# A change to a kernel

A Trainium2 kernel in raw Bass. Each change is traced through the code before it is run; then its result is given, and at the end why.

## The inputs

From the reference program:

~~~python
kernel_name = 'mk_vit_tower_cls_d1_tok_img1024_r4_7c8c5a'
~~~

The reference program's inputs, by name, type and shape:

~~~text
x: float32 [8, 64, 256, 4]
cls_tok: float32 [1, 1, 256]
L0_tok_Wq_w: float32 [64, 64]
L0_tok_Wq_b: float32 [64]
L0_tok_Wk_w: float32 [64, 64]
L0_tok_Wk_b: float32 [64]
L0_tok_Wv_w: float32 [64, 64]
L0_tok_Wv_b: float32 [64]
L0_tok_w_bias: float32 [256, 256]
L0_tok_out_w: float32 [256, 256]
L0_tok_out_b: float32 [256]
L0_tok_ln_g: float32 [256]
L0_tok_ln_b: float32 [256]
L0_tok_local_mask: bool [256, 256]
L0_attn_Wq: float32 [256, 256]
L0_attn_Wk: float32 [256, 256]
L0_attn_Wv: float32 [256, 256]
L0_attn_Wb: float32 [16, 256]
L0_attn_Wo: float32 [256, 256]
L0_attn_conv_q: float32 [256, 4]
L0_attn_conv_k: float32 [256, 4]
L0_attn_conv_v: float32 [256, 4]
L0_attn_o_norm_w: float32 [16]
L0_ffn_Wg: float32 [8, 256]
L0_ffn_W1: float32 [8, 512, 256]
L0_ffn_W2: float32 [8, 512, 256]
L0_ffn_W3: float32 [8, 256, 512]
~~~

## The kernel

This version passes the check below. Parts that the changes do not touch are left out, as marked.

~~~python
from contextlib import ExitStack
import concourse.bass as bass
from concourse import mybir
F32 = mybir.dt.float32
I32 = mybir.dt.int32
U32 = mybir.dt.uint32
BF16 = mybir.dt.bfloat16
U8 = mybir.dt.uint8
ALU = mybir.AluOpType
ACT = mybir.ActivationFunctionType
AX = mybir.AxisListType.X
ds = bass.ds
P = 128
B, F, L, H, D = 8, 64, 256, 4, 64
C = H * F
T = L + 1
NH, HD = 16, C // 16
TAPS = 4
RING = 16
PART = RING // 2
E, FF, TOPK = 8, 512, 2
CJ = C // P
FJ = FF // P
TT = L // P
NTILE = B * TT + 1
# ... lines 26 to 28 left out
ROW = C + 2
REGION = B * T + P
EPS_LN = 1e-5
# ... lines 32 to 34 left out
class Steps:
    def __init__(self, eng, sem):
        self.eng, self.sem, self.base, self.n = eng, sem, 0, 0
    def mark(self, ins):
        ins.then_inc(self.sem, 1)
        self.n += 1
        return self.base + self.n
    def link(self, ins):
        self.eng.wait_ge(self.sem, self.mark(ins))
# ... lines 44 to 56 left out
def vit_block(nc, x_ch, x_tok, cls_tok, tWq, tWk, tWv, tbq, tbk, tbv, w_bias, mask, out_w, out_b, ln_g, ln_b,
              aWq, aWk, aWv, aWb, aWo, conv_q, conv_k, conv_v, o_norm, Wg, W1, W2, W3, out):
    with ExitStack() as ctx:
        def sb(name, shape, dt=F32):
            return ctx.enter_context(nc.sbuf_tensor(name, shape, dt))
        def sem(name):
            return ctx.enter_context(nc.semaphore(name))
        expert_in = nc.dram_tensor("expert_in", [E * REGION, ROW], F32).ap()
        pair_out = nc.dram_tensor("pair_out", [TOPK * (NTILE * P + 1), C], F32).ap()
        ident = sb("ident", [P, P])
        ones = sb("ones", [P, P])
        before = sb("before", [P, P])
        bdq = sb("bdq", [P, P])
        bdkv = sb("bdkv", [P, 2, P])
        neg_bq = sb("neg_bq", [P, 1])
        kv_bias = sb("kv_bias", [P, 2, 2, D])
        ew = sb("ew", [P, 2, L])
        wmask8 = sb("wmask8", [P, 2, L], U8)
        wmask = sb("wmask", [P, 2, L])
# ... lines 76 to 78 left out
        lnb = sb("lnb", [P, C])
# ... lines 80 to 89 left out
        x1T = big[:, 0:CJ * B * T].rearrange("p (j b t) -> p j b t", j=CJ, b=B)
        squares = big[:, 0:HD * T].rearrange("p (d t) -> p d t", d=HD)
        nbk = squares
        x2 = big[:, :].rearrange("p (n c) -> p n c", c=ROW)
# ... lines 94 to 121 left out
        xtok = lent(0, [2, TT, C])
        kvb = lent(1024, [2, CJ, L])
        ekv = lent(2048, [2, 2, 2, C])
# ... lines 125 to 127 left out
        hs = lent(6144, [TT, C])
        x1 = lent(6656, [2, TT, C])
        x1c = lent(7680, [C])
        pre = cut(0, [3, T + TAPS - 1])
# ... lines 132 to 135 left out
        squares_q = cut(0, [HD, T])
        vL = cut(WORK - HD * T, [HD, T])
        qS = cut(0, [RING, HD, HD])
        prod = cut(4096, [2, HD, HD + 1])
        outer = cut(4640, [HD, HD])
        S = cut(4896, [HD, HD])
        u = cut(5152, [HD])
        pairs = wqkv[:, 0:2, :, :].rearrange("p w j (m d) -> p (w j m d)", d=HD)[:, 0:PART * HD * 8].rearrange(
            "p (t m d) -> p t m d", t=PART, m=HD)
        fours = wqkv[:, 2, :, :].rearrange("p j c -> p (j c)").rearrange("p (t m d) -> p t m d", t=PART, m=HD)
        eights = outw[:, 0, :].rearrange("p (t m d) -> p t m d", t=PART, m=HD)
# ... lines 147 to 151 left out
        xsT = cut(4612, [2, C])
# ... lines 153 to 155 left out
        ys = cut(7684, [2, C])
        got = cut(0, [NTILE, TOPK, C])
        stats = sb("stats", [P, 2, 2, 6])
        mv = sb("mv", [P, 2, TT, 2])
# ... lines 160 to 165 stand in the diff
        top = sb("top", [P, NTILE, 8])
        topi = sb("topi", [P, NTILE, 8], U32)
        topf = sb("topf", [P, NTILE, TOPK])
        iota_e = sb("iota_e", [P, E])
        iota_t = sb("iota_t", [P, NT])
        hot = sb("hot", [P, TOPK, NTILE, E])
# ... lines 172 to 175 left out
        token2 = sb("token2", [P, NTILE])
# ... lines 177 to 183 left out
        slot = sb("slot", [P, TOPK, NTILE], U32)
        zslot = sb("zslot", [P, E], I32)
        gate = sb("gate", [P, TOPK, NTILE])
        gexp = sb("gexp", [P, NTILE])
# ... lines 188 to 198 left out
        kvp = [ps[:, n, :].rearrange("p (j c) -> p j c", j=CJ) for n in range(2)]
        qp = ps[:, 2, :].rearrange("p (j l) -> p j l", j=CJ)
        ndp = [ps[:, 3 + n, :].rearrange("p (w l) -> p w l", w=2) for n in range(2)]
# ... lines 202 to 207 stand in the diff
        ld_down = sem("ld_down")
        zslot_ready = sem("zslot_ready")
        zeroed = sem("zeroed")
        near_step = sem("near_step")
        near_ready = sem("near_ready")
# ... lines 213 to 218 left out
        ew_ready = sem("ew_ready")
        wm_ready = sem("wm_ready")
# ... lines 221 to 233 left out
        x1T_ready = sem("x1T_ready")
        c_ready = sem("c_ready")
        qkv_ready = sem("qkv_ready")
        taken = sem("taken")
        pad_ready = sem("pad_ready")
# ... lines 239 to 247 left out
        var_ready = sem("var_ready")
        rstd_ready = sem("rstd_ready")
# ... lines 250 to 252 left out
        scan_step = sem("scan_step")
# ... lines 254 to 282 left out
        ht_ready = sem("ht_ready")
        hidT_ready = sem("hidT_ready")
        y2_ready = sem("y2_ready")
# ... lines 286 to 312 stand in the diff
        for n, (w, c) in enumerate(((aWk, conv_k), (aWq, conv_q), (aWv, conv_v))):
            attn_loads += [(wqkv[:, n, :, :], w.rearrange("(a p) t -> p a t", p=P)),
# ... lines 315 to 321 stand in the diff
                          (w2[:, e, :, :], W2[e].rearrange("(a p) f -> p a f", p=P))]
        N_FFN = 16 * len(ffn_loads)
        def ge(eng, s, v):
            if not (isinstance(v, int) and v <= 0):
                eng.wait_ge(s, v)
        def apart(eng, s, v):
            if not isinstance(v, int):
                v = eng.to_reg(v)
                eng.wait_ge(ld_small, N_SMALL)
# ... lines 331 to 333 left out
        def _(sp):
            def load_x(b):
                sp.dma_start(xT[:, b.slot, :, :], x_ch[ds(b.n, 1), :, :].rearrange("o (a p) l -> p (o a) l", p=P)
                             ).then_inc(x_loaded[b.slot], 16)
# ... lines 338 to 348 stand in the diff
            def reload_x(b):
                ge(sp, q_ready, b.n - 1)
                ge(sp, h_taken, b.n - 1)
                load_x(b)
            reload_x(fixed(2))
            for b in range(B):
                if b + 3 < B:
                    reload_x(fixed(b + 3))
                for n in range(6):
                    if n == 3:
                        sp.wait_ge(taken, 7 * b + 7)
                        sp.dma_start(betaL[b * NH:(b + 1) * NH, :], bet[0:NH, b % 2, :]).then_inc(brelay[b % 2], 16)
                    w, m = n // 2, n % 2
                    at = b * NH + m * (P // HD)
                    dst = vL[at:at + P // HD, :, :] if w == 2 else kq[at:at + P // HD, w, :, :]
                    sp.wait_ge(act_ready, 6 * b + n + 1)
                    sp.dma_start(dst, act_[:, n % 3, :]).then_inc(relay[n % 3], 16)
            for dst, src in ffn_loads:
                sp.dma_start(dst, src).then_inc(ld_ffn, 16)
            for b in range(B):
                if b == 0:
                    sp.wait_ge(o_ready, 1)
                if b >= 2:
                    sp.wait_ge(p_ready, b - 1)
                    sp.wait_ge(oc_ready, b - 1)
                for m in range(CJ):
                    at = b * NH + m * (P // HD)
                    sp.dma_start(oT[:, b % 2, m, :], kq[at:at + P // HD, 1, :, :]).then_inc(oT_loaded[b % 2], 16)
            for s in range(2):
                sp.wait_ge(oT_loaded[s], 32 * (B // 2))
            for e in range(E):
                sp.dma_start(w3[:, e, :, :], W3[e].rearrange("(a p) c -> p a c", p=P)).then_inc(ld_down, 16)
            sp.wait_ge(pool_const, 10)
            sp.wait_ge(zslot_ready, 1)
            for e in range(E):
                row = sp.value_load(zslot[0:1, e:e + 1], min_val=0, max_val=E * REGION - P)
                sp.dma_start(expert_in[ds(row, P), :], zero_rows).then_inc(zeroed, 16)
            sp.wait_ge(etab_ready, 1)
            sp.wait_ge(zeroed, 16 * E)
            sp.wait_ge(scattered, 16 * TOPK * NTILE)
            def load_tile(j):
                row = sp.value_load(row_i[0:1, ds(j.n, 1)], min_val=0, max_val=E * REGION - P)
                sp.dma_start(xs[:, j.slot, :], expert_in[ds(row, P), :]).then_inc(xs_loaded[j.slot], 16)
            load_tile(fixed(0))
            load_tile(fixed(1))
            with sp.Fori(0, (NT - 2) // 2) as i:
                for j in pair(i)[:2]:
                    sp.wait_ge(xst_ready, j.n - 1)
                    sp.wait_ge(pair_ready, j.n - 1)
                    load_tile(j)
            for s in range(2):
                sp.wait_ge(ys_stored[s], 16 * (NT // 2))
            flat = pair_out[:, :].rearrange("(t k) c -> t (k c)", k=TOPK)
            for b in range(B):
                at = 1 + TT * P * b
                sp.dma_start(got[:, TT * b:TT * (b + 1), :, :].rearrange("p n k c -> p n (k c)"),
                             flat[at:at + TT * P, :].rearrange("(n p) c -> p n c", p=P)).then_inc(got_loaded[b], 16)
# ... lines 406 to 412 stand in the diff
                else:
                    sp.dma_start(out[:, 0, :], h[0:B, NTILE - 1, :]).then_inc(stored, 16)
            sp.wait_ge(stored, 16 * (B + 1))
        @block.gpsimd
        def _(pool):
# ... lines 418 to 420 left out
            nc.gpsimd.memset(eps_ln[:, :], EPS_LN).then_inc(pool_const, 1)
            nc.gpsimd.memset(ones[:, :], 1.0).then_inc(pool_const, 1)
            st.link(nc.gpsimd.memset(ident[:, :], 0.0))
            nc.gpsimd.affine_select(out=ident[:, :], in_=ident[:, :], compare_op=ALU.not_equal, fill=1.0,
# ... lines 425 to 434 left out
            st.link(nc.gpsimd.iota(token2[:, :], pattern=[[TOPK * P, NTILE]], base=TOPK, channel_multiplier=TOPK,
# ... lines 436 to 439 left out
            def newton(y, v, t, ready):
                st.link(nc.gpsimd.tensor_tensor(t, y, y, ALU.mult))
                step = st.mark(nc.gpsimd.tensor_tensor(t, v, t, ALU.mult))
                apart(pool, pool_step, step)
                st.link(nc.gpsimd.tensor_scalar(t, t, -0.5, 1.5, ALU.mult, ALU.add))
                nc.gpsimd.tensor_tensor(y, y, t, ALU.mult).then_inc(ready, 1)
            def rsqrt(number, n=TT, rows=P):
                v, y, t = newv[0:rows, 0:n], rstd[0:rows, 0, 0:n], newt[0:rows, 0:n]
                apart(pool, var_ready, number + 1)
                step = st.mark(nc.gpsimd.tensor_scalar(v, mv[0:rows, 0, 0:n, 1], EPS_LN, None, ALU.add))
                apart(pool, pool_step, step)
                st.link(nc.gpsimd.tensor_scalar(y.bitcast(I32), v.bitcast(I32), -0.5, float(SEED), ALU.mult, ALU.add))
                for k in range(3):
                    st.link(nc.gpsimd.tensor_tensor(t, y, y, ALU.mult))
                    step = st.mark(nc.gpsimd.tensor_tensor(t, v, t, ALU.mult))
                    apart(pool, pool_step, step)
                    st.link(nc.gpsimd.tensor_scalar(t, t, -0.5, 1.5, ALU.mult, ALU.add))
                    last = nc.gpsimd.tensor_tensor(y, y, t, ALU.mult)
                    if k < 2:
                        st.link(last)
                last.then_inc(rstd_ready, 1)
            def mix(b):
                pool.wait_ge(x_loaded[b.slot], 32 * b.half + 32)
                nc.gpsimd.tensor_tensor(xtok[:, b.slot, :, :], xtok[:, b.slot, :, :],
                                        outb[:, :].unsqueeze(1).to_broadcast([P, TT, C]),
                                        ALU.add).then_inc(xb_ready, 1)
                for lt in range(2):
                    pool.wait_ge(ek_ready, 2 * b.n + (lt + 1))
                    nc.gpsimd.tensor_tensor(
                        ekv[:, b.slot, lt, 0, :].rearrange("p (j c) -> p j c", j=CJ),
                        ekv[:, b.slot, lt, 1, :].rearrange("p (j c) -> p j c", j=CJ),
                        kvb[:, lt, :, P:2 * P], ALU.mult).then_inc(ekv_ready, 1)
            def turn(b, prev):
                if b is not None:
                    mix(b)
# ... lines 475 to 482 stand in the diff
                turn(fixed(n), fixed(n - 1))
            base, per = st.n, st.n - start_of
            with pool.Fori(0, (B - PEEL) // 2) as i:
# ... lines 486 to 492 left out
            newton(root[:, :], sumsq[:, :], roott[:, :], root_ready)
            G = nc.gpsimd.tensor_tensor
            def read_S(t, n):
                apart(pool, scan_step, 8 * t + 8)
                q_t = kq[:, 1, :, ds(t, 1)].rearrange("p d o -> p (o d)")
                G(qS[:, n % RING, :, :], S, q_t.unsqueeze(1).to_broadcast([P, HD, HD]), ALU.mult).then_inc(q_read, 1)
            def sum_piece(t, n):
# ... lines 500 to 507 left out
                if k < 4:
                    x, y = slice(at + 2 * k, at + 2 * k + 2), slice(2 * k, 2 * k + 2)
                    last = G(pairs[:, y], qS[:, x, :, 0:8], qS[:, x, :, 8:16], ALU.add)
                elif k < 6:
                    y = slice(4 * k - 16, 4 * k - 12)
                    last = G(fours[:, y], pairs[:, y, :, 0:4], pairs[:, y, :, 4:8], ALU.add)
                elif k == 6:
                    last = G(eights, fours[:, :, :, 0:2], fours[:, :, :, 2:4], ALU.add)
                else:
                    o = kq[:, 1, :, ds(t - (2 * PART - 1), PART)].rearrange("p m t -> p t m")
                    last = G(o, eights[:, :, :, 0], eights[:, :, :, 1], ALU.add)
# ... lines 519 to 526 left out
                    read_S(i * RING + (n + RING), n)
                    sum_piece(i * RING + (n + RING), n)
            read_S(T - 1, 0)
            pool.wait_ge(root_near, 2)
# ... lines 531 to 549 stand in the diff
                        rows = P if n < NTILE - 1 else B
                        for k in range(TOPK):
                            nc.gpsimd.indirect_dma_start(
                                out=expert_in, out_offset=bass.IndirectOffsetOnAxis(ap=slot[0:rows, k, n:n + 1], axis=0),
                                in_=x2[0:rows, n, :], in_offset=None).then_inc(scattered, 16)
# ... lines 555 to 559 left out
                    in_=ys[:, j.slot, :], in_offset=None).then_inc(ys_stored[j.slot], 16)
            results_out(fixed(0))
            results_out(fixed(1))
# ... lines 563 to 568 stand in the diff
                act.wait_ge(norm_step, n + 1)
# ... lines 570 to 582 stand in the diff
                    ge(act, nd_ready, 2 * b.n - 2)
                    nc.scalar.activation(ekv[:, b.slot, lt, 1, :].rearrange("p (j c) -> p j c", j=CJ),
                                         kvb[:, lt, :, 0:P], ACT.Exp).then_inc(ek_ready, 1)
                act.wait_ge(q_ready, b.n + 1)
                ge(act, y_ready, b.n)
                nc.scalar.activation(eq[:, :, :], qp, ACT.Exp, bias=neg_bq[:, 0:1], scale=-1.0).then_inc(eq_ready, 1)
            def mix_back(b):
                act.wait_ge(tr_ready, b.n + 1)
                nc.scalar.copy(x1T[:, :, ds(b.n, 1), 1:T].rearrange("p j o t -> p j (o t)"), trp
                               ).then_inc(x1T_ready, 1)
            def unit_in(b, n):
# ... lines 594 to 597 left out
                nc.scalar.copy(pre[:, n % 3, TAPS - 1:], bank)
                ge(act, act_ready, 6 * b.n + (n - 2))
                nc.scalar.mul(conv[:, n % 3, :], bank, taps[:, w, m, 3:4]).then_inc(taken, 1)
# ... lines 601 to 604 left out
            def beta_out(b):
                act.wait_ge(qkv_ready, 7 * b.n + 7)
                ge(act, brelay[b.slot], 16 * b.half)
                nc.scalar.copy(bet[0:NH, b.slot, :], ps[0:NH, 6 + b.slot, 0:T]).then_inc(taken, 1)
            def turn(b, prev, old):
                if old is not None:
                    for n in range(3):
                        unit_in(old, n)
                if b is not None:
                    mix_front(b)
                if old is not None:
# ... lines 616 to 620 left out
                    for n in range(3, 6):
                        unit_out(old, n)
                if prev is not None:
# ... lines 624 to 629 stand in the diff
            with act.Fori(0, (B - PEEL) // 2) as i:
                older, prev, one, two = around(i)
                turn(one, prev, older)
# ... lines 633 to 640 left out
            nc.scalar.activation(betaL[:, :], betaL[:, :], ACT.Exp, scale=-1.0).then_inc(beta_exp, 1)
# ... lines 642 to 646 left out
            def put_v(t, n):
                ge(act, scan_step, 8 * t - 12 if n >= 2 else 0)
                nc.scalar.activation(prod[:, n % 2, :, HD:HD + 1], vL[:, :, ds(t, 1)], ACT.Copy,
# ... lines 650 to 663 left out
            def near_rsqrt(b):
                rows, w = (P, TT) if b < B else (B, 1)
                act.wait_ge(var_ready, 2 * B + 2 + b)
                y = rstd[0:rows, b % 2, 0:w]
                nc.scalar.activation(y, mv[0:rows, b % 2, 0:w, 1], ACT.Ln, bias=eps_ln[0:rows, 0:1]
                                     ).then_inc(near_step, 1)
                act.wait_ge(near_step, b + 1)
                nc.scalar.activation(y, y, ACT.Exp, scale=-0.5).then_inc(near_ready, 1)
            near_rsqrt(0)
            for n in range(B + 1):
# ... lines 674 to 679 left out
                nc.scalar.copy(x2T[:, :, 0:w, 0:rows],
# ... lines 681 to 683 left out
            nc.scalar.activation(gexp[:, :], gexp[:, :], ACT.Exp).then_inc(ge_ready, 1)
            def transposed_in(j):
                act.wait_ge(xst_ready, j.n + 1)
                ge(act, gt_ready, j.n - 1)
                nc.scalar.copy(xsT[:, j.slot, :], ps[:, 4, 0:C]).then_inc(xsT_ready, 1)
# ... lines 689 to 692 left out
            def transposed_hidden(j):
                act.wait_ge(ht_ready, j.n + 1)
                ge(act, y2_ready, j.n - 1)
                nc.scalar.copy(hidT[:, j.slot, :], ps[:, 5, :]).then_inc(hidT_ready, 1)
            def result(j):
                act.wait_ge(y2_ready, j.n + 1)
                ge(act, ys_stored[j.slot], 16 * j.half)
                nc.scalar.copy(ys[:, j.slot, :], ps[:, 6, 0:C]).then_inc(ys_ready, 1)
            def turn(j, last, coming):
                silu(j)
                if last is not None:
                    transposed_hidden(last)
                if coming is not None:
                    transposed_in(coming)
                if last is not None:
# ... lines 708 to 714 left out
                for k in range(1, 5):
                    turn(tiles[k], tiles[k - 1], tiles[k + 1])
            for n in range(NT - 4, NT):
# ... lines 718 to 723 stand in the diff
            V = nc.vector
            def variance(src, n, rows=P, s=0):
                for t in range(n):
                    last = st.mark(V.bn_stats(stats[0:rows, 0, t, :], src(t)))
                apart(dve, dve_step, last)
                for t in range(n):
                    last = V.bn_aggr(mv[0:rows, s, t, :], stats[0:rows, 0, t, :])
                    if t < n - 1:
# ... lines 732 to 750 stand in the diff
                    ge(dve, ekv_ready, 2 * b.n + (lt - 1))
                    V.tensor_tensor(kvb[:, lt, :, :], kvp[lt],
                                    kv_bias[:, :, :, :].rearrange("p w r d -> p (w r d)").unsqueeze(1)
                                    .to_broadcast([P, CJ, 2 * P]), ALU.add).then_inc(kvb_ready, 1)
            def mixed(b):
                dve.wait_ge(eq_ready, b.n + 1)
                ge(dve, h_ready, b.n - 1)
                for j in range(CJ):
                    dve.wait_ge(nd_ready, 2 * b.n + (j + 1))
                    last = st.mark(V.scalar_tensor_tensor(out=den1[:, j, :], in0=eq[:, j, :], scalar=1.0,
                                                          in1=ndp[j][:, 1, :], op0=ALU.add, op1=ALU.mult))
                dve.wait_ge(dve_step, last)
                st.link(V.reciprocal(den1[:, :, :], den1[:, :, :]))
                for j in range(CJ):
                    last = V.tensor_tensor(yT[:, b.slot, j, :], ndp[j][:, 0, :], den1[:, j, :], ALU.mult)
                    if j == 0:
                        st.mark(last)
                last.then_inc(y_ready, 1)
            def first_variance(b):
                dve.wait_ge(h_ready, b.n + 1)
                dve.wait_ge(xb_ready, b.n + 1)
                V.tensor_tensor(hs[:, :, :], outp, xtok[:, b.slot, :, :], ALU.add).then_inc(h_taken, 1)
                dve.wait_ge(h_taken, b.n + 1)
                variance(lambda t: hs[:, t, :], TT)
            def h_tile(b, t):
                return h[:, ds(2 * b.n + t, 1), :].rearrange("p o c -> p (o c)")
            def first_norm(b):
                st.link(normed(2 * b.n + 1, lambda t: hs[:, t, :], lambda t: hs[:, t, :], TT))
                st.link(V.tensor_tensor(hs[:, :, :], hs[:, :, :], lng[:, :].unsqueeze(1).to_broadcast([P, TT, C]),
                                        ALU.mult))
                ht = h[:, ds(2 * b.n, TT), :]
                step = st.mark(V.tensor_tensor(ht, hs[:, :, :], lnb[:, :].unsqueeze(1).to_broadcast([P, TT, C]),
                                               ALU.add))
                apart(dve, dve_step, step)
                variance(lambda t: h_tile(b, t), TT)
            def second_norm(b):
                ge(dve, tr_ready, b.n - 1)
                normed(2 * b.n + 2, lambda t: x1[:, b.slot, t, :], lambda t: h_tile(b, t), TT).then_inc(x1_ready, 1)
            def convolve(b, half):
                units = range(3 * half, 3 * half + 3)
                steps = {}
                for k in (2, 1, 0):
                    for n in units:
                        if k == 2:
                            dve.wait_ge(taken, 7 * b.n + (n + 1))
                        else:
                            dve.wait_ge(dve_step, steps[n])
                        c = conv[:, n % 3, :]
                        last = V.scalar_tensor_tensor(out=c, in0=pre[:, n % 3, k:T + k],
                                                      scalar=taps[:, n // 2, n % 2, k:k + 1],
                                                      in1=c, op0=ALU.mult, op1=ALU.add)
                        if k:
                            steps[n] = st.mark(last)
                        else:
                            last.then_inc(conv_ready, 1)
            def turn(b, prev, old):
                if prev is not None:
                    mixed(prev)
                if b is not None:
                    keys_values(b)
                if prev is not None:
                    first_variance(prev)
                if old is not None:
                    convolve(old, 0)
                if prev is not None:
                    first_norm(prev)
                if old is not None:
                    convolve(old, 1)
# ... lines 819 to 824 stand in the diff
                start_of = st.n
                turn(fixed(n), fixed(n - 1), fixed(n - 2))
            base, per = st.n, st.n - start_of
# ... lines 828 to 836 left out
            st.link(V.tensor_scalar(betaL[:, :], betaL[:, :], 1.0, None, ALU.add))
            V.reciprocal(betaL[:, :], betaL[:, :]).then_inc(beta_ready, 1)
            dve.wait_ge(beta_ready, 1)
            st.link(V.tensor_scalar(nbeta[:, :], betaL[:, :], -1.0, None, ALU.mult))
            dve.wait_ge(sq_ready, 1)
            V.tensor_reduce(sumsq[:, :], squares.rearrange("p d t -> p t d"), AX, ALU.add).then_inc(sum_ready, 1)
# ... lines 843 to 845 left out
            st.link(V.tensor_reduce(eps_q[:, :], squares_q.rearrange("p d t -> p t d"), AX, ALU.add))
            st.link(V.tensor_scalar(eps_q[:, :], eps_q[:, :], EPS * EPS, EPS * HD, ALU.max, ALU.mult))
            dve.wait_ge(root_ready, 1)
            st.link(V.tensor_tensor(nbeta[:, :], nbeta[:, :], root[:, :], ALU.mult))
            step = st.mark(V.tensor_tensor(nbk, kq[:, 0, :, :], nbeta[:, :].unsqueeze(1).to_broadcast([P, HD, T]),
                                           ALU.mult))
            dve.wait_ge(dve_step, step)
            st.link(V.tensor_tensor(kq[:, 0, :, :], kq[:, 0, :, :], root[:, :].unsqueeze(1).to_broadcast([P, HD, T]),
# ... lines 854 to 868 stand in the diff
                    dve.wait_ge(scan_step, 8 * t + (i + 1))
# ... lines 870 to 877 stand in the diff
                    dve.wait_ge(scan_step, 8 * t + (i + 5))
                    V.tensor_tensor(S[:, m, :], S[:, m, :], outer[:, m, :], ALU.add).then_inc(scan_step, 1)
            step(0, 0, True)
# ... lines 881 to 883 left out
            for t, n in ((T - 1 - PART, PART), (T - 1, 1)):
                dve.wait_ge(q_read, t + n)
                last = V.tensor_reduce(kq[:, 1, :, t:t + n].rearrange("p m t -> p t m"),
                                       qS[:, t % RING:t % RING + n, :, :], AX, ALU.add).then_inc(o_done, 1)
            dve.wait_ge(o_sq, 2)
            st.link(V.tensor_reduce(sumsq[:, :], squares.rearrange("p d t -> p t d"), AX, ALU.add))
            V.scalar_tensor_tensor(out=sumsq[:, :], in0=sumsq[:, :], scalar=1.0 / HD, in1=eps_q[:, :],
                                   op0=ALU.mult, op1=ALU.add).then_inc(norm_step, 1)
            dve.wait_ge(root_ready, 2)
            V.tensor_tensor(kq[:, 1, :, :], kq[:, 1, :, :], root[:, :].unsqueeze(1).to_broadcast([P, HD, T]),
                            ALU.mult).then_inc(o_ready, 1)
            V.tensor_scalar(wo[:, :, :], wo[:, :, :], onw[:, 0:1], None, ALU.mult).then_inc(wo_ready, 1)
            def residual(b):
                rows, w = (P, TT) if b < B else (B, 1)
                dve.wait_ge(p_ready, b + 1)
                acc = ps[:, b % 2, :].rearrange("p (t c) -> p t c", t=TT)
# ... lines 900 to 908 stand in the diff
                tiles = slice(2 * b, 2 * b + w)
                dve.wait_ge(sc_ready, b + 1)
                V.tensor_copy(scores[0:rows, tiles, :],
                              ps[0:rows, 4 + b % 2, 0:w * E].rearrange("p (t e) -> p t e", t=w)).then_inc(sc_taken, 1)
                dve.wait_ge(sc_taken, b + 1)
                for n in range(2 * b, 2 * b + w):
                    last = st.mark(V.max(top[0:rows, n, :], scores[0:rows, n, :]))
                dve.wait_ge(dve_step, last)
                for n in range(2 * b, 2 * b + w):
                    last = st.mark(V.max_index(topi[0:rows, n, :], top[0:rows, n, :], scores[0:rows, n, :]))
                dve.wait_ge(dve_step, last)
                st.link(V.tensor_copy(topf[0:rows, tiles, :], topi[0:rows, tiles, 0:TOPK]))
                for k in range(TOPK):
                    last = st.mark(V.tensor_tensor(hot[0:rows, k, tiles, :],
                                                   topf[0:rows, tiles, k:k + 1].to_broadcast([rows, w, E]),
                                                   iota_e[0:rows, :].unsqueeze(1).to_broadcast([rows, w, E]),
                                                   ALU.is_equal))
                st.mark(V.tensor_copy(x2[0:rows, tiles, C + 1], topf[0:rows, tiles, 0]))
                if b == B:
                    last = st.mark(V.memset(hots[:, b % 2, 0:w, :], 0.0))
                dve.wait_ge(dve_step, last)
                V.tensor_tensor(hots[0:rows, b % 2, 0:w, :], hot[0:rows, 0, tiles, :], hot[0:rows, 1, tiles, :],
                                ALU.add).then_inc(hot_ready, 1)
            def slots(b):
                rows, w = (P, TT) if b < B else (B, 1)
                tiles = slice(2 * b, 2 * b + w)
                bank = ps[:, 6 + b % 2, 0:(TT + 1) * E].rearrange("p (t e) -> p t e", e=E)
                dve.wait_ge(rank_ready, b + 1)
                V.tensor_tensor(place[:, 0:w, :], bank[:, 0:w, :],
                                tot[:, b, :].unsqueeze(1).to_broadcast([P, w, E]), ALU.add).then_inc(place_ready, 1)
                V.tensor_tensor(tot[:, b + 1, :], tot[:, b, :], bank[:, TT, :], ALU.add).then_inc(place_ready, 1)
                dve.wait_ge(place_ready, 2 * b + 2)
                last = st.mark(V.tensor_tensor(pick[0:rows, :, 0:w, :], hot[0:rows, :, tiles, :],
                                               place[0:rows, 0:w, :].unsqueeze(1).to_broadcast([rows, TOPK, w, E]),
                                               ALU.mult))
                dve.wait_ge(dve_step, last)
                st.link(V.tensor_reduce(slotf[0:rows, :, 0:w], pick[0:rows, :, 0:w, :], AX, ALU.add))
                V.tensor_copy(slot[0:rows, :, tiles], slotf[0:rows, :, 0:w]).then_inc(slot_ready, 1)
            V.memset(top[:, NTILE - 1, :], 0.0)
# ... lines 948 to 967 left out
            for e in range(E):
                st.link(V.tensor_tensor(start[:, e + 1:e + 2], start[:, e:e + 1], ntile_f[:, e:e + 1], ALU.add))
            def by_tile(v):
                return v.unsqueeze(1).to_broadcast([P, NT, E])
            tiles = iota_t[:, :].unsqueeze(2).to_broadcast([P, NT, E])
            step = st.mark(V.tensor_tensor(cmp[:, :, :], tiles, by_tile(start[:, 0:E]), ALU.is_ge))
            st.mark(V.tensor_tensor(tile_row[:, :, :], tiles, by_tile(start[:, 0:E]), ALU.subtract))
            dve.wait_ge(dve_step, step)
            st.mark(V.tensor_reduce(etab_f[:, :], cmp[:, :, :], AX, ALU.add))
            st.mark(V.tensor_tensor(sel[:, :, 0:E - 1], cmp[:, :, 0:E - 1], cmp[:, :, 1:E], ALU.subtract))
            st.link(V.tensor_copy(sel[:, :, E - 1], cmp[:, :, E - 1]))
            st.link(V.scalar_tensor_tensor(out=tile_row[:, :, :], in0=tile_row[:, :, :], scalar=float(P),
                                           in1=by_tile(count[:, :]), op0=ALU.mult, op1=ALU.min))
            st.link(V.tensor_tensor(tile_row[:, :, :], tile_row[:, :, :], by_tile(region[:, :]), ALU.add))
            st.link(V.tensor_tensor(tile_row[:, :, :], tile_row[:, :, :], sel[:, :, :], ALU.mult))
            st.mark(V.tensor_reduce(row_f[:, :], tile_row[:, :, :], AX, ALU.add))
            st.link(V.tensor_scalar(etab_f[:, :], etab_f[:, :], -1.0, None, ALU.add))
            st.mark(V.tensor_copy(row_i[:, :], row_f[:, :]))
# ... lines 986 to 988 left out
            st.link(V.tensor_scalar(gate[:, 0, :], gexp[:, :], 1.0, None, ALU.add))
            st.link(V.reciprocal(gate[:, 0, :], gate[:, 0, :]))
            st.link(V.tensor_tensor(gate[:, 1, :], gexp[:, :], gate[:, 0, :], ALU.mult))
            def pairs_of(j):
                dve.wait_ge(xs_loaded[j.slot], 16 * j.half + 16)
                V.tensor_tensor(other[:, j.slot:j.slot + 1], xs[:, j.slot, C + 1:C + 2], etab_f[:, ds(j.n, 1)],
# ... lines 995 to 997 left out
                V.tensor_tensor(pair_id[:, j.slot:j.slot + 1], other[:, j.slot:j.slot + 1],
                                xs[:, j.slot, C:C + 1], ALU.add).then_inc(pair_ready, 1)
            def gated(j):
# ... lines 1001 to 1004 left out
                V.tensor_tensor(hid[:, j.slot, :], sil, ps[:, 2 + j.slot, :], ALU.mult).then_inc(hid_ready, 1)
# ... lines 1006 to 1008 left out
                for j in pair(i)[:2]:
                    gated(j)
            for b in range(B + 1):
# ... lines 1012 to 1037 stand in the diff
                    ge(pe, kvb_ready, 2 * b.n + (lt - 1))
                    for j in range(CJ):
                        last = mm(kvp[lt][:, j, :], xT[:, b.slot, j, lt * P:(lt + 1) * P],
                                  bdkv[:, :, :].rearrange("p w c -> p (w c)"), start=True, stop=True)
# ... lines 1042 to 1046 left out
            def sums(b):
                pe.wait_ge(ekv_ready, 2 * b.n + 2)
                ge(pe, y_ready, b.n)
                for j in range(CJ):
                    for w in range(2):
                        for s in range(2):
                            last = mm(ndp[j][:, w, :], ekv[:, b.slot, s, w, j * P:(j + 1) * P], ew[:, s, :],
                                      start=(s == 0), stop=(s == 1))
                    last.then_inc(nd_ready, 1)
            def project(b):
                pe.wait_ge(y_ready, b.n + 1)
                ge(pe, x1T_ready, b.n + 1)
# ... lines 1059 to 1063 left out
            def turn_x1(b):
                pe.wait_ge(x1_ready, b.n + 1)
                for t in range(TT):
                    for j in range(CJ):
                        last = nc.tensor.transpose(trp[:, j, t * P:(t + 1) * P], x1[:, b.slot, t, j * P:(j + 1) * P],
                                                   ident[:, :])
                last.then_inc(tr_ready, 1)
            def proj(b, units):
                rhs = [x1T[:, j, ds(b.n, 1), :].rearrange("p o t -> p (o t)") for j in range(CJ)]
# ... lines 1073 to 1082 left out
            def turn(b, prev, old, coming):
                if old is not None:
                    pe.wait_ge(x1T_ready, old.n + 2)
                    proj(old, range(0, 3))
                if prev is not None:
                    project(prev)
                if b is not None:
                    if isinstance(b.n, int) and b.n == 0:
                        pe.wait_ge(ew_ready, 1)
                    sums(b)
                if old is not None:
                    proj(old, range(3, 7))
                if coming is not None:
# ... lines 1096 to 1103 stand in the diff
                turn(fixed(n), fixed(n - 1), fixed(n - 2), fixed(n + 1) if n < PEEL - 1 else None)
            with pe.Fori(0, (B - PEEL) // 2) as i:
                older, prev, one, two = around(i)
# ... lines 1107 to 1111 left out
            def attn_out(b):
# ... lines 1113 to 1118 left out
                for t in range(w):
                    for m in range(CJ):
                        lhsT = oT[:, b % 2, m, 1 + t * P:1 + (t + 1) * P] if b < B else oTc[:, m, :]
                        last = mm(ps[0:rows, b % 2, t * C:(t + 1) * C], lhsT, wo[:, m, :],
                                  start=(m == 0), stop=(m == CJ - 1))
                last.then_inc(p_ready, 1)
            def score(b):
# ... lines 1126 to 1128 left out
                for t in range(w):
                    for j in range(CJ):
                        last = nc.tensor.transpose(
                            ps[:, 2 + b % 2, :].rearrange("p (j t r) -> p j t r", j=CJ, t=TT)[:, j, t, 0:rows],
                            x2[0:rows, 2 * b + t, j * P:(j + 1) * P], ident[0:rows, 0:rows])
# ... lines 1134 to 1163 left out
            pe.wait_ge(ld_ffn, N_FFN)
# ... lines 1165 to 1256 left out
~~~

## The check

Each version is built for the chip and then run in the instruction-level simulator with its race detector on. The run must end, and the outputs must be finite and agree with the reference within bounds. A version can fail by a data race, a semaphore race, a deadlock, NaN or inf, wrong values, a read of memory that it has not written, or a refusal by the build. The simulator fills memory that was never written with NaN and refuses most reads of bytes that still belong to an earlier tile.

## Change 1, to the kernel above

~~~diff
--- before.py
+++ after.py
@@ -160,6 +160,8 @@
         rstd = sb("rstd", [P, 2, TT])
         newv = sb("newv", [P, TT])
         newt = sb("newt", [P, TT])
+        var_eps = sb("var_eps", [P, 2, TT])
+        refined = sb("refined", [P, 2, TT])
         eps_ln = sb("eps_ln", [P, 1])
         cst = sb("cst", [P, 10])
         scores = sb("scores", [P, NTILE, E])
@@ -202,6 +204,7 @@
         outp = ps[:, 5, :].rearrange("p (t c) -> p t c", t=TT)
         trp = ps[:, 5, :].rearrange("p (j t) -> p j t", j=CJ)
         clp = ps[:, 7, 0:CJ * B].rearrange("p (j b) -> p j b", j=CJ)
+        ld_first = sem("ld_first")
         ld_small = sem("ld_small")
         ld_attn = sem("ld_attn")
         ld_ffn = sem("ld_ffn")
@@ -286,27 +289,29 @@
         ys_ready = sem("ys_ready")
         ys_stored = [sem(f"ys_stored{s}") for s in range(2)]
         got_loaded = [sem(f"got_loaded{n}") for n in range(B + 1)]
-        fin_ready = sem("fin_ready")
+        share_ready = sem("share_ready")
+        half_ready = sem("half_ready")
+        fin_ready = [sem(f"fin_ready{s}") for s in range(2)]
         stored = sem("stored")
         dve_step = sem("dve_step")
         act_step = sem("act_step")
         pool_step = sem("pool_step")
-        N_SMALL, N_ATTN, N_FFN = 0, 0, 0
         small_loads = [
             (bdq[0:F, 0:D], tWq), (bdq[F:P, D:P], tWq),
             (bdkv[0:F, 0, 0:D], tWk), (bdkv[F:P, 0, D:P], tWk),
             (bdkv[0:F, 1, 0:D], tWv), (bdkv[F:P, 1, D:P], tWv)]
+        first_loads = small_loads + [
+            (neg_bq[0:D, :], tbq), (neg_bq[D:P, :], tbq),
+            (h[0:B, NTILE - 1, :], cls_tok.partition_broadcast(B))]
+        for r in range(2):
+            first_loads += [(kv_bias[:, 0, r, :], tbk.partition_broadcast(P)),
+                            (kv_bias[:, 1, r, :], tbv.partition_broadcast(P))]
         plain_loads = [
-            (neg_bq[0:D, :], tbq), (neg_bq[D:P, :], tbq),
             (ew[:, :, :], w_bias.rearrange("(a p) t -> p a t", p=P)),
             (wmask8[:, :, :], mask.rearrange("(a p) t -> p a t", p=P)),
             (outw[:, :, :], out_w.rearrange("(a p) t -> p a t", p=P)),
             (outb[:, :], out_b.partition_broadcast(P)), (lng[:, :], ln_g.partition_broadcast(P)),
-            (lnb[:, :], ln_b.partition_broadcast(P)),
-            (h[0:B, NTILE - 1, :], cls_tok.partition_broadcast(B))]
-        for r in range(2):
-            plain_loads += [(kv_bias[:, 0, r, :], tbk.partition_broadcast(P)),
-                            (kv_bias[:, 1, r, :], tbv.partition_broadcast(P))]
+            (lnb[:, :], ln_b.partition_broadcast(P))]
         attn_loads = [(wb[:, :, :], aWb.rearrange("(a p) t -> p a t", p=P)),
                       (wo[:, :, :], aWo.rearrange("(a p) t -> p a t", p=P)),
                       (wg[:, :, :], Wg.rearrange("(a p) t -> p a t", p=P))]
@@ -315,7 +320,7 @@
                            (taps[:, n, :, :], c.rearrange("(a p) t -> p a t", p=P))]
         for r in range(P // HD):
             attn_loads.append((onw[r * HD:(r + 1) * HD, :], o_norm))
-        N_SMALL, N_ATTN = 16 * (len(small_loads) + len(plain_loads)), 16 * len(attn_loads)
+        N_FIRST, N_SMALL, N_ATTN = 16 * len(first_loads), 16 * len(plain_loads), 16 * len(attn_loads)
         ffn_loads = []
         for e in range(E):
             ffn_loads += [(w1[:, e, :, :], W1[e].rearrange("(a p) f -> p a f", p=P)),
@@ -338,11 +343,9 @@
                 sp.dma_start(xtok[:, b.slot, :, :], x_tok[ds(b.n, 1), :, :].rearrange("o (a p) c -> p (o a) c", p=P)
                              ).then_inc(x_loaded[b.slot], 16)
             load_x(fixed(0))
-            for dst, src in plain_loads:
-                sp.dma_start(dst, src).then_inc(ld_small, 16)
             sp.wait_ge(blocks0, 2)
-            for dst, src in small_loads:
-                sp.dma_start(dst, src).then_inc(ld_small, 16)
+            for dst, src in first_loads:
+                sp.dma_start(dst, src).then_inc(ld_first, 16)
             load_x(fixed(1))
             for dst, src in attn_loads:
                 sp.dma_start(dst, src).then_inc(ld_attn, 16)
@@ -406,7 +409,7 @@
             sp.dma_start(got[0:B, NTILE - 1, :, :].rearrange("p k c -> p (k c)"),
                          flat[1 + TT * P * B:1 + TT * P * B + B, :]).then_inc(got_loaded[B], 16)
             for b in range(B + 1):
-                sp.wait_ge(fin_ready, b + 1)
+                sp.wait_ge(fin_ready[b % 2], b // 2 + 1)
                 if b < B:
                     sp.dma_start(out[b, 1:T, :].rearrange("(n p) c -> p n c", p=P),
                                  h[:, TT * b:TT * (b + 1), :]).then_inc(stored, 16)
@@ -475,8 +478,8 @@
                 if prev is not None:
                     rsqrt(2 * prev.n + 1)
                     rsqrt(2 * prev.n + 2)
+            rsqrt(0, 1, B)
             pool.wait_ge(ld_small, N_SMALL)
-            rsqrt(0, 1, B)
             turn(fixed(0), None)
             for n in range(1, PEEL):
                 start_of = st.n
@@ -531,19 +534,10 @@
             newton(root[:, :], sumsq[:, :], roott[:, :], root_ready)
             st.link(nc.gpsimd.tensor_copy(x2[:, :, C], token2[:, :]))
             nc.gpsimd.memset(zero_rows, 0.0).then_inc(pool_const, 1)
-            def refine(b):
-                rows, w = (P, TT) if b < B else (B, 1)
-                v = newv[0:rows, 0:w]
-                pool.wait_ge(var_ready, 2 * B + 2 + b)
-                st.link(nc.gpsimd.tensor_scalar(v, mv[0:rows, b % 2, 0:w, 1], EPS_LN, None, ALU.add))
-                pool.wait_ge(near_ready, b + 1)
-                newton(rstd[0:rows, b % 2, 0:w], v, newt[0:rows, 0:w], rstd_ready)
             for b in range(B + 4):
                 if b < B:
                     pool.wait_ge(oT_loaded[b % 2], 32 * (b // 2 + 1))
                     nc.gpsimd.tensor_copy(oTc[:, :, b], oT[:, b % 2, :, 0]).then_inc(oc_ready, 1)
-                if b <= B:
-                    refine(b)
                 if b >= 3:
                     pool.wait_ge(slot_ready, b - 2)
                     for n in range(TT * (b - 3), min(TT * (b - 2), NTILE)):
@@ -563,6 +557,11 @@
             with pool.Fori(0, (NT - 2) // 2) as i:
                 for j in pair(i)[:2]:
                     results_out(j)
+            for b in range(1, B, 2):
+                pool.wait_ge(share_ready, b + 1)
+                pool.wait_ge(half_ready, 2 * b + 2)
+                nc.gpsimd.tensor_tensor(h[:, 2 * b:2 * b + 2, :], h[:, 2 * b:2 * b + 2, :],
+                                        got[:, 2 * b:2 * b + 2, 1, :], ALU.add).then_inc(fin_ready[1], 1)
         @block.scalar
         def _(act):
             def near_root(n):
@@ -570,13 +569,11 @@
                 nc.scalar.activation(root[:, :], sumsq[:, :], ACT.Ln).then_inc(act_step, 1)
                 act.wait_ge(act_step, n + 2)
                 nc.scalar.activation(root[:, :], root[:, :], ACT.Exp, scale=-0.5).then_inc(root_near, 1)
-            act.wait_ge(ld_small, N_SMALL)
-            act.wait_ge(wm_ready, 1)
-            nc.scalar.activation(ew[:, :, :], ew[:, :, :], ACT.Exp).then_inc(ew_ready, 1)
+            for dst, src in plain_loads:
+                act.dma_start(dst, src).then_inc(ld_small, 16)
+            act.wait_ge(ld_first, N_FIRST)
             nc.scalar.mul(neg_bq[:, :], neg_bq[:, :], -1.0).then_inc(act_step, 1)
             act.wait_ge(act_step, 1)
-            act.wait_ge(c_ready, 2)
-            nc.scalar.copy(x1T[:, :, :, 0], clp).then_inc(x1T_ready, 1)
             def mix_front(b):
                 for lt in range(2):
                     act.wait_ge(kvb_ready, 2 * b.n + (lt + 1))
@@ -624,6 +621,10 @@
                     mix_back(prev)
             act.wait_ge(pad_ready, 1)
             turn(fixed(0), None, None)
+            act.wait_ge(wm_ready, 1)
+            nc.scalar.activation(ew[:, :, :], ew[:, :, :], ACT.Exp).then_inc(ew_ready, 1)
+            act.wait_ge(c_ready, 2)
+            nc.scalar.copy(x1T[:, :, :, 0], clp).then_inc(x1T_ready, 1)
             turn(fixed(1), fixed(0), None)
             for n in range(2, PEEL):
                 turn(fixed(n), fixed(n - 1), fixed(n - 2))
@@ -718,6 +719,12 @@
                 turn(fixed(n), fixed(n - 1), fixed(n + 1) if n < NT - 1 else None)
             transposed_hidden(fixed(NT - 1))
             result(fixed(NT - 1))
+            for b in range(B + 1):
+                rows, w = (P, TT) if b < B else (B, 1)
+                act.wait_ge(got_loaded[b], 16)
+                for n in range(2 * b, 2 * b + w):
+                    last = nc.scalar.mul(got[0:rows, n, 1, :], got[0:rows, n, 1, :], gate[0:rows, 1, n:n + 1])
+                last.then_inc(share_ready, 1)
         @block.vector
         def _(dve):
             st = Steps(dve, dve_step)
@@ -732,19 +739,15 @@
                         st.mark(last)
                 last.then_inc(var_ready, 1)
             def normed(number, dst, src, n, rows=P, s=0):
-                dve.wait_ge(rstd_ready, number + 1)
+                if number is not None:
+                    dve.wait_ge(rstd_ready, number + 1)
                 for t in range(n):
                     last = V.tensor_scalar(dst(t), src(t), mv[0:rows, s, t, 0:1], rstd[0:rows, s, t:t + 1],
                                            ALU.subtract, ALU.mult)
                 return last
-            def layer_norm(number, dst, src, n, rows=P):
-                variance(src, n, rows)
-                return normed(number, dst, src, n, rows)
             V.memset(pre[:, :, 0:TAPS - 1], 0.0).then_inc(pad_ready, 1)
-            dve.wait_ge(ld_small, N_SMALL)
-            st.link(V.tensor_copy(wmask[:, :, :], wmask8[:, :, :]))
-            V.tensor_tensor(ew[:, :, :], ew[:, :, :], wmask[:, :, :], ALU.mult).then_inc(wm_ready, 1)
-            layer_norm(0, lambda t: x1c[0:B, :], lambda t: h[0:B, NTILE - 1, :], 1, B).then_inc(c_ready, 1)
+            dve.wait_ge(ld_first, N_FIRST)
+            variance(lambda t: h[0:B, NTILE - 1, :], 1, B)
             def keys_values(b):
                 for lt in range(2):
                     dve.wait_ge(kv_ready, 2 * b.n + (lt + 1))
@@ -819,6 +822,10 @@
                 if prev is not None:
                     second_norm(prev)
             turn(fixed(0), None, None)
+            normed(0, lambda t: x1c[0:B, :], lambda t: h[0:B, NTILE - 1, :], 1, B).then_inc(c_ready, 1)
+            dve.wait_ge(ld_small, N_SMALL)
+            st.link(V.tensor_copy(wmask[:, :, :], wmask8[:, :, :]))
+            V.tensor_tensor(ew[:, :, :], ew[:, :, :], wmask[:, :, :], ALU.mult).then_inc(wm_ready, 1)
             turn(fixed(1), fixed(0), None)
             dve.wait_ge(ld_attn, N_ATTN)
             for n in range(2, PEEL):
@@ -854,15 +861,16 @@
                                     ALU.mult))
             V.memset(S, 0.0).then_inc(scan_ready, 1)
             dve.wait_ge(scan_ready, 1)
-            halves = [slice(0, HD // 2), slice(HD // 2, HD)]
-            wide = [P, HD // 2, HD]
+            CUT = HD // 2 - 1
+            halves = [slice(0, CUT), slice(CUT, HD)]
+            wide = [[P, CUT, HD], [P, HD - CUT, HD]]
             def step(t, n, first=False):
                 bk_t = nbk[:, :, ds(t, 1)].rearrange("p d o -> p (o d)")
                 k_t = kq[:, 0, :, ds(t, 1)].rearrange("p d o -> p (o d)")
                 for i, m in enumerate(halves):
                     if not first:
                         dve.wait_ge(scan_step, 8 * t + (i - 1))
-                    V.tensor_tensor(prod[:, n, m, 0:HD], S[:, m, :], bk_t.unsqueeze(1).to_broadcast(wide),
+                    V.tensor_tensor(prod[:, n, m, 0:HD], S[:, m, :], bk_t.unsqueeze(1).to_broadcast(wide[i]),
                                     ALU.mult).then_inc(scan_step, 1)
                 dve.wait_ge(bv_put, t + 1)
                 for i, m in enumerate(halves):
@@ -870,8 +878,8 @@
                     V.tensor_reduce(u[:, m], prod[:, n, m, :], AX, ALU.add).then_inc(scan_step, 1)
                 for i, m in enumerate(halves):
                     dve.wait_ge(scan_step, 8 * t + (i + 3))
-                    V.tensor_tensor(outer[:, m, :], u[:, m].unsqueeze(2).to_broadcast(wide),
-                                    k_t.unsqueeze(1).to_broadcast(wide), ALU.mult).then_inc(scan_step, 1)
+                    V.tensor_tensor(outer[:, m, :], u[:, m].unsqueeze(2).to_broadcast(wide[i]),
+                                    k_t.unsqueeze(1).to_broadcast(wide[i]), ALU.mult).then_inc(scan_step, 1)
                 if not first:
                     dve.wait_ge(q_read, t)
                 for i, m in enumerate(halves):
@@ -900,9 +908,16 @@
                 st.link(V.tensor_tensor(h[0:rows, 2 * b:2 * b + w, :], h[0:rows, 2 * b:2 * b + w, :],
                                         acc[0:rows, 0:w, :], ALU.add))
                 variance(lambda t: h[0:rows, 2 * b + t, :], w, rows, b % 2)
+                dve.wait_ge(var_ready, 2 * B + 2 + b)
+                st.link(V.tensor_scalar(var_eps[0:rows, b % 2, 0:w], mv[0:rows, b % 2, 0:w, 1], EPS_LN, None, ALU.add))
             def norm(b):
                 rows, w = (P, TT) if b < B else (B, 1)
-                normed(2 * B + 1 + b, lambda t: x2[0:rows, 2 * b + t, 0:C], lambda t: h[0:rows, 2 * b + t, :], w, rows,
+                y, v, t = (a[0:rows, b % 2, 0:w] for a in (rstd, var_eps, refined))
+                dve.wait_ge(near_ready, b + 1)
+                st.link(V.tensor_tensor(t, y, y, ALU.mult))
+                st.link(V.scalar_tensor_tensor(out=t, in0=t, scalar=-0.5, in1=v, op0=ALU.mult, op1=ALU.mult))
+                st.link(V.scalar_tensor_tensor(out=y, in0=t, scalar=1.5, in1=y, op0=ALU.add, op1=ALU.mult))
+                normed(None, lambda t: x2[0:rows, 2 * b + t, 0:C], lambda t: h[0:rows, 2 * b + t, :], w, rows,
                        b % 2).then_inc(x2_ready, 1)
             def best(b):
                 rows, w = (P, TT) if b < B else (B, 1)
@@ -1012,26 +1027,18 @@
                 rows, w = (P, TT) if b < B else (B, 1)
                 dve.wait_ge(got_loaded[b], 16)
                 for n in range(2 * b, 2 * b + w):
-                    last = st.mark(V.scalar_tensor_tensor(out=h[0:rows, n, :], in0=got[0:rows, n, 0, :],
-                                                          scalar=gate[0:rows, 0, n:n + 1], in1=h[0:rows, n, :],
-                                                          op0=ALU.mult, op1=ALU.add))
-                dve.wait_ge(dve_step, last)
-                for n in range(2 * b, 2 * b + w):
-                    last = V.scalar_tensor_tensor(out=h[0:rows, n, :], in0=got[0:rows, n, 1, :],
-                                                  scalar=gate[0:rows, 1, n:n + 1], in1=h[0:rows, n, :],
-                                                  op0=ALU.mult, op1=ALU.add)
-                    if n < 2 * b + w - 1:
-                        st.mark(last)
-                last.then_inc(fin_ready, 1)
+                    last = V.scalar_tensor_tensor(out=h[0:rows, n, :], in0=got[0:rows, n, 0, :],
+                                                  scalar=gate[0:rows, 0, n:n + 1], in1=h[0:rows, n, :],
+                                                  op0=ALU.mult, op1=ALU.add).then_inc(half_ready, 1)
+                if b % 2 == 0:
+                    dve.wait_ge(share_ready, b + 1)
+                    dve.wait_ge(half_ready, 2 * b + w)
+                    V.tensor_tensor(h[0:rows, 2 * b:2 * b + w, :], h[0:rows, 2 * b:2 * b + w, :],
+                                    got[0:rows, 2 * b:2 * b + w, 1, :], ALU.add).then_inc(fin_ready[0], 1)
         @block.tensor
         def _(pe):
             mm = nc.tensor.matmul
             pe.wait_ge(pool_const, 9)
-            pe.wait_ge(c_ready, 1)
-            for j in range(CJ):
-                last = nc.tensor.transpose(clp[:, j, :], x1c[0:B, j * P:(j + 1) * P], ident[0:B, 0:B])
-            last.then_inc(c_ready, 1)
-            pe.wait_ge(ld_small, N_SMALL)
             def front(b):
                 pe.wait_ge(x_loaded[b.slot], 32 * b.half + 32)
                 for lt in range(2):
@@ -1096,8 +1103,14 @@
                     front(coming)
                 if prev is not None:
                     turn_x1(prev)
+            pe.wait_ge(ld_first, N_FIRST)
             front(fixed(0))
+            pe.wait_ge(c_ready, 1)
+            for j in range(CJ):
+                last = nc.tensor.transpose(clp[:, j, :], x1c[0:B, j * P:(j + 1) * P], ident[0:B, 0:B])
+            last.then_inc(c_ready, 1)
             turn(fixed(0), None, None, fixed(1))
+            pe.wait_ge(ld_small, N_SMALL)
             turn(fixed(1), fixed(0), None, fixed(2))
             pe.wait_ge(ld_attn, N_ATTN)
             for n in range(2, PEEL):
~~~

### Trace

1. Hunks in order.
- SBUF: `var_eps`, `refined`, both [P, 2, TT] fp32.
- Semaphores: `ld_first`, `share_ready`, `half_ready` added; `fin_ready` becomes a pair.
- Load lists: `first_loads` and `plain_loads` are re-split, with new constants.
- SP: issues `first_loads` after `blocks0`; final waits use `fin_ready[b % 2]`.
- Pool: `rsqrt(0, 1, B)` goes before the `ld_small` wait; `refine` is removed; a tail adds odd blocks.
- ACT: issues `plain_loads`; the `ew` exponential and the `clp` copy move after turn 0; a tail scales `got[..., 1, :]`.
- DVE: the class-token norm is split around turn 0; scan halves become unequal; Newton moves into `norm`; the final combination is split by parity.
- PE: the `clp` transpose moves after `front(fixed(0))`.

2. Load counts. `first_loads` holds 6 + 3 + 4 = 13 DMAs, so `N_FIRST` is 208. `plain_loads` holds 6, so `N_SMALL` is 96. Every wait is for the full total, which is what shows that several DMAs in flight together on one semaphore have all landed (DMA page: an intermediate value does not tell which bytes landed). ACT is an HWDGE issuer, so its plain copies are legal. The old SP code issued the same plain loads with no preceding dependency except `load_x(fixed(0))`, so their destinations need no earlier memset.

3. Does each consumer wait on the right total?
- `bdq`, `bdkv`: PE has `pe.wait_ge(ld_first, N_FIRST)` before `front(fixed(0))`.
- `kv_bias` and the class row of `h`: DVE waits `ld_first` before `variance`.
- `neg_bq`: ACT waits `ld_first` before its in-place `mul`, and `act_step` 1 after it.
- `outb`: Pool waits `ld_small` before `mix(0)`.
- `wmask8`, `ew`, `lng`, `lnb`: DVE waits `ld_small` before the mask and turn 1, whose `first_norm(0)` is the first use of `lng`.
- `outw`: PE waits `ld_small` before turn 1, the first with `project`.
- The Pool's early `rsqrt(0, 1, B)` reads only `mv`, after `var_ready` 1.
No consumer is left without its load.

4. Does the reordered start form a cycle?
- PE: `front(0)` has only non-positive `kvb_ready` waits, so `kv_ready` reaches 2 and q is made.
- DVE: `variance` gives `var_ready` 1; `keys_values(0)` gives `kvb_ready` 2; `normed(0)` waits `rstd_ready` 1.
- Pool: `rsqrt(0)` waits only `var_ready` 1, so `rstd_ready` becomes 1. `c_ready` goes to 1, and the PE transpose takes it to 2.
- ACT: turn 0 needs `kvb_ready` 1, 2 and `q_ready` 1. Then `wm_ready` 1 comes from DVE after `ld_small`, whose DMAs ACT issued first. `ew_ready` 1 follows.
- PE turn 0: `ew_ready`, then `ekv_ready` 2 from Pool `mix(0)`, fed by `ek_ready` 1 and 2. `front(1)` needs `kvb_ready` up to 2, already there.
- DVE turn 1: `mixed(0)` needs `nd_ready` 2 from that `sums(0)`. ACT `mix_front(1)` needs `kvb_ready` 3, which DVE gives after `mixed(0)`.
- PE turn 1: `project(0)` wants `x1T_ready` 1, from the `clp` copy that precedes ACT turn 1.
The chain has no loop.

5. Are `mv`, `rstd` and bank 7 safe in the longer gap? Between `variance` and `normed(0)` DVE runs only `keys_values(0)`, which uses `kvb`. The next `mv[:, 0]` write is `first_variance(0)` in turn 1, later on DVE. Pool's next `rstd` write waits `var_ready` 2, raised after that. `clp` is bank 7; `front` uses banks 0 to 2, `sums` 3 and 4, `outp` and `trp` 5. Projection work for old block 0 waits `x1T_ready` 2, after the ACT copy of `clp`. The bank does not collide.

6. Scan halves. C = 256 and HD = 16, so `CUT` = 7: slices 0:7 and 7:16, widths 7 and 9. `wide[0]` is [P, 7, 16] and `wide[1]` is [P, 9, 16]; they match `S[:, m, :]`, `prod[:, n, m, 0:HD]` and `outer`. `u[:, m]` has 7 or 9 entries and matches its reduce. Each step still makes eight increments. At t = 0 the last is 8; at t = 1, i = 0 the wait is 7, the first half's S update; at i = 1 it is 8. `read_S(t)` waits 8t + 8, both halves. `put_v` waits 8t − 12 = 8(t−2) + 4, the second reduce of step t − 2. The middle and last steps keep these formulas. Closed.

7. Newton on DVE. The variance number: 1 for the class token plus 2B, so `residual(b)` raises `var_ready` to 2B + 2 + b, exactly the value DVE waits before `V.tensor_scalar(var_eps...)`. That write is linked. `norm(b)` waits `near_ready` b + 1, so ACT's Ln into `rstd[:, b % 2]` and its in-place Exp there are finished. t = y², then t = −0.5·y²·v, then y = (t + 1.5)·y: the old formula. Each of the three is linked, as the Vector page demands for same-engine read after write. For b = 8 the shapes are [8, 1] throughout.

8. Can ACT overwrite `rstd` early? `near_rsqrt(b + 2)` waits `var_ready` 2B + 4 + b, which DVE raises in `residual(b + 2)`. The DVE call order there is left out; `mv[:, b % 2]` already required `norm(b)` before `residual(b + 2)`, since both versions reuse it by parity. The new reads sit inside `norm(b)` and share that bound.

9. What ordering went with `refine`? DVE used to be behind Pool's `x2[:, :, C]` copy and the `zero_rows` memset. DVE now writes columns 0:C and C + 1, not C. The scatter that reads column C is issued by Pool after its own linked copy. `zero_rows` is read by SP after `pool_const` 10. Its address is left out, but it has to survive until the zeroing DMAs, which follow `zslot_ready`. Pool's earlier scan reads precede `root_ready` 2, which DVE still awaits. `oTc` and `oT` reuse rests on `oc_ready` and `p_ready`, unchanged. Nobody else waits for the higher `rstd_ready` values: `normed(None, ...)` skips that wait.

10. Final combination. ACT waits `got_loaded[b]` 16 and scales plane 1 by `gate[..., 1, n]`, a [P, 1] operand as in the `taps` multiply. Was `gate` written by then? DVE links it before its tile work, and `got_loaded` follows `ys_stored`, which follows that work. DVE's `scalar_tensor_tensor` uses plane 0, disjoint bytes; its add of plane 1 for even blocks waits `share_ready` b + 1.
`half_ready`: two per block, so after b = 1 it is 4 = 2b + 2, after b = 7 it is 16, after b = 8 it is 17 = 2b + w. `share_ready` is b + 1 after ACT's block b; only the last multiply increments, and ScalarE is strict FIFO per the Trainium skill.
Even blocks 0, 2, 4, 6, 8 give `fin_ready[0]` 1 to 5; odd 1, 3, 5, 7 give `fin_ready[1]` 1 to 4. SP awaits b // 2 + 1: block 0 needs 1, block 5 needs 3, block 8 needs 5. Each counter has one producing engine. Pool touches only SBUF, and the odd-block tiles are disjoint from those DVE is on. Pool waits for both the half and the share before its add.

11. Tail deadlock: Pool's tail follows `results_out`, which SP needs before loading `got`; ACT's follows the last `result`; DVE waits only on ACT and itself. No loop. SBUF growth is 32 data bytes per partition.

12. Weighing. No failure was reached. The riskiest new access is Pool's in-place add on odd tiles of `h` with ACT-scaled `got`; `pool.wait_ge(share_ready, b + 1)` and `pool.wait_ge(half_ready, 2 * b + 2)` close it. Left-out DVE call order and buffer placement remain a small doubt. The forecast is a pass.

Verdict before the run: it passes the check (chance of passing: 86 in 100).

### Result

The version passed the check.

## Why change 1 passed

A near version deadlocked:

~~~text
DeadlockException: Deadlock detected!
simulate(): machine quiescent with 17 timeline(s) still parked — deadlock:
  core 0 I-1663: parked on SemWait { wait: SyncWait { sync_type: semaphore, id: 135, ant_name: Some("pad_ready"), wait_mode: sem_ge_imm, wait_value: Some(1), wait_reg: None }, receive_overhead_ns: 4 }
  core 0 I-2510: parked on SemWait { wait: SyncWait { sync_type: semaphore, id: 124, ant_name: Some("eq_ready"), wait_mode: sem_ge_imm, wait_value: Some(1), wait_reg: None }, receive_overhead_ns: 11 }
[cut]
~~~

From that version to this one:

~~~diff
--- before.py
+++ after.py
@@ -746,4 +746,5 @@
                                            ALU.subtract, ALU.mult)
                 return last
+            V.memset(pre[:, :, 0:TAPS - 1], 0.0).then_inc(pad_ready, 1)
             dve.wait_ge(ld_first, N_FIRST)
             variance(lambda t: h[0:B, NTILE - 1, :], 1, B)
~~~

The change rewrites the start of the DVE program: `layer_norm`, the mask product and the old `ld_small` wait go, and new lines stand around `V.memset(pre[:, :, 0:TAPS - 1], 0.0).then_inc(pad_ready, 1)`. That memset is the only printed increment of `pad_ready`, and ACT stops at `act.wait_ge(pad_ready, 1)` before `turn(fixed(0), None, None)`. It is kept here ahead of `dve.wait_ge(ld_first, N_FIRST)`, and it depends on no wait, so ACT goes on.

The near version lacks only that line. Its message shows an instruction parked on `pad_ready` with wait value 1, which fits the ACT wait. Another is parked on `eq_ready` at 1. `eq_ready` comes from ACT's `mix_front`, reached only past the `pad_ready` wait, and DVE waits for it in `mixed(0)` by `dve.wait_ge(eq_ready, b.n + 1)`. So DVE likely stands in turn 1 behind ACT. The message, cut as printed here, shows neither engine names nor the other 15 timelines.

The rule comes from the code and the message: a wait with no increment left in the program is never met. The memset also fills the padding columns of `pre` that `convolve` reads.

The trace in hindsight. The forecast was right. Step 4 decided it, following the start chain to its end without a loop, but it began ACT at turn 0 and left out `act.wait_ge(pad_ready, 1)`, the wait on which the near version stops. Step 9 misleads only by the word "now" in "DVE now writes columns 0:C and C + 1": those writes are not new, since the old `norm` and `best` already made them. Step 11 is false in "DVE waits only on ACT and itself": DVE's final loop also has `dve.wait_ge(got_loaded[b], 16)`, which SP's loads of `got` raise. No loop follows, because SP issues all those loads before its first `fin_ready` wait. Steps 8, 9 and 10 leaned partly on left-out lines: the DVE call order, the address of `zero_rows`, and the waits in `results_out`, which tie `ys_stored` to DVE's tile work. The pass settles those doubts for the simulator's run only; the chip was not run.

To carry over. When a change rewrites an engine's opening lines, list every semaphore that other engines await from that stretch, and confirm that each still has its increment ahead of any wait that depends on it.
